# A change to a kernel

A Trainium2 kernel in raw Bass. Each change is traced through the code before it is run; then its result is given, and at the end why.

## The inputs

The reference program's inputs, by name, type and shape:

~~~text
x: float32 [8, 128, 512]
itok_B_2_6: int32 [8]
itok_Bx16_0_63: int32 [8, 16]
itok_B_207_1644: int32 [8]
condB_codebook: float32 [8]
itok_B_3_7: int32 [8]
L0_cond_W_gate: float32 [1376, 512]
L0_cond_W_up: float32 [1376, 512]
L0_cond_W_down: float32 [512, 1376]
L0_cond_A_gate: float32 [1, 16, 16, 512]
L0_cond_B_gate: float32 [1, 16, 1376, 16]
L0_cond_A_up: float32 [1, 16, 16, 512]
L0_cond_B_up: float32 [1, 16, 1376, 16]
L0_cond_A_down: float32 [1, 16, 16, 1376]
L0_cond_B_down: float32 [1, 16, 512, 16]
L1_cond_Wq: float32 [4096, 512]
L1_cond_Wk: float32 [1024, 512]
L1_cond_Wv: float32 [1024, 512]
L1_cond_Wo: float32 [512, 4096]
L1_cond_q_norm_w: float32 [128]
L1_cond_k_norm_w: float32 [128]
L1_cond_k_cache: float32 [64, 32, 8, 128]
L1_cond_v_cache: float32 [64, 32, 8, 128]
L2_cond_weight: float32 [512, 512]
L2_cond_scale_log: float32 [512, 4, 1]
L2_cond_lora_A: float32 [64, 512]
L2_cond_lora_B: float32 [512, 64]
L3_cond_weight: float32 [8, 512, 512]
~~~

## The kernel

This version passes the check below. Parts that the changes do not touch are left out, as marked.

~~~python
from contextlib import ExitStack
import numpy as np
import concourse.bass as bass
from concourse import mybir
F32 = mybir.dt.float32
F32R = mybir.dt.float32r
BF16 = mybir.dt.bfloat16
I32 = mybir.dt.int32
ALU = mybir.AluOpType
ACT = mybir.ActivationFunctionType
AX_X = mybir.AxisListType.X
P = 128
B, T, HID = 8, 128, 512
C = HID // P
F = 1376
FC = 11
FTAIL = F - (FC - 1) * P
RANK = 16
HALF = 4
HT = HALF * T
LR = HALF * RANK
D, HQ, HK = 128, 32, 8
REP = HQ // HK
NPP, PSIZE = 16, 32
L = NPP * PSIZE
LC = L // P
KEYS = L + T
KC = KEYS // P
SPLIT = KEYS // 2
QW = REP * D
QKV = QW + 2 * D
DEPTH = 4
UNITS = HK * B
LORA2 = 64
NCODE = 8
EPS = 1e-06
SCALE = 1.0 / float(np.sqrt(D))
NEG = -1e30
TWO_PI = 6.283185307179586
PI_A = 6.28125
PI_B = float(np.float32(TWO_PI - PI_A).view(np.uint32) & np.uint32(0xFFFFF000))
PI_B = float(np.uint32(PI_B).view(np.float32))
PI_C = float(np.float32(TWO_PI - PI_A - PI_B))
ROUND = 12582912.0
PI_IN = 3.1415925
LOWEST = -3.0e38
class Unit:
    def __init__(self, turn, k):
        self.turn, self.k = turn, k
    def __add__(self, n):
        return Unit(self.turn, self.k + n)
    def exists(self):
        return self.turn is not None or 0 <= self.k < UNITS
    def back(self, n):
        return self.turn is not None or self.k >= n
    def new_head(self):
        return self.k % B == 0 and self.exists() and (self.turn is not None or self.k > 0)
    @property
    def seq(self):
        return self.k % B
    @property
    def head(self):
        return self.k // B if self.turn is None else self.turn + self.k // B
    def count(self, per, n):
        return self.k * per + n if self.turn is None else self.turn * (B * per) + (self.k * per + n)
    def heads(self, per, n):
        return (self.k // B) * per + n if self.turn is None else self.turn * per + ((self.k // B) * per + n)
def run_steps(engine, step):
    for k in range(DEPTH):
        step(Unit(None, k))
    with engine.Fori(0, HK - 1) as turn:
        for k in range(DEPTH, DEPTH + B):
            step(Unit(turn, k))
    for k in range(UNITS - B + DEPTH, UNITS + DEPTH - 1):
        step(Unit(None, k))
def staged(u, kind, c):
    n = c // 2 + 1 + (2 if kind == "out" else 0)
    return u.heads(4 * 16, 16 * n)
def p_slot(u, h):
    return 2 * (u.k % 2) + h if h < 2 else 2 + h
def rows(m):
    return P if m < FC - 1 else FTAIL
def cond_resid_kernel(nc, ins, out):
    ctx = ExitStack()
    with ctx:
        def dram(name, shape):
            return nc.dram_tensor(name, shape, F32, kind="Internal").ap()
        def sem(name):
            return ctx.enter_context(nc.semaphore(name))
        def keep(name, shape, dt=F32):
            return ctx.enter_context(nc.sbuf_tensor(name, shape, dt))
# ... lines 92 to 94 left out
        sc0 = ctx.enter_context(nc.psum_tensor("sc0", [P, 2, 512], F32))
        sc1 = ctx.enter_context(nc.psum_tensor("sc1", [P, 2, 512], F32))
        ring0 = ctx.enter_context(nc.psum_tensor("ring0", [P, 512], F32))
        ring1 = ctx.enter_context(nc.psum_tensor("ring1", [P, 512], F32))
        o_ps = ctx.enter_context(nc.psum_tensor("o_ps", [P, 512], F32))
        proj_ps = ctx.enter_context(nc.psum_tensor("proj_ps", [P, 512], F32))
        score_ps = [sc0, sc1]
        ring = [ring0, ring1]
        gate_ps = [sc0[:, 0, :], sc0[:, 1, :]]
# ... lines 104 to 110 left out
        idx = keep("idx", [1, B * NPP + 2 * B], I32)
        l0 = ExitStack()
        def l0_sb(name, shape, dt=F32):
            return l0.enter_context(nc.sbuf_tensor(name, shape, dt))
        wg = l0_sb("wg", [P, C, F])
        wu = l0_sb("wu", [P, C, F])
        xT0 = l0_sb("xT0", [P, C, HT])
        lbg = l0_sb("lbg", [LR, F])
        lbu = l0_sb("lbu", [LR, F])
# ... lines 120 to 127 left out
        e_sb = l0_sb("e_sb", [P, 2, HT])
        r_sb = l0_sb("r_sb", [P, HT])
# ... lines 130 to 139 left out
        def l1_sb(name, shape, dt=F32):
            return l1.enter_context(nc.sbuf_tensor(name, shape, dt))
# ... lines 142 to 173 left out
        top = l1_sb("top", [P, 8])
        bias = l1_sb("bias", [P, 8])
        total = l1_sb("total", [P, 8])
        inv = l1_sb("inv", [P, 8])
        l1.close()
        l2 = ExitStack()
        def l2_sb(name, shape, dt=F32):
            return l2.enter_context(nc.sbuf_tensor(name, shape, dt))
        w2 = l2_sb("w2", [P, C, HID])
        w3 = l2_sb("w3", [P, 2, C, HID])
        x2T = l2_sb("x2T", [P, 2, C, T])
        x3T = l2_sb("x3T", [P, 2, C, T])
        l2.close()
        names = """idx_in x_in xT_in xT_in2 lbg_in2 lbu_in2 lad_in lbg_in lbu_in lbd_in wd_in l2_in code_in nw_in len_in
        ident_set iota_set blk_set const_set w2_put w2_in w2_ready delta delta_copied scale_exp w2_loaded
        t_gate t_up tb_gate tb_up gate_up exp_g inv_g gated act_set t_down tb_down down x1_added
        step_done ang_ready sin_ready rope_ready mask_ready x1T x1h x1l wqkv_h wqkv_l wo_h wo_l
        q_done kv_done q_copied k_copied q_sq k_sq q_ss k_ss q_var k_var q_pow k_pow
        qcos qsin qrope kcos ksin ksum krope kcT qT knT kch qh knh kcl ql knl
        score max_begun topped biased exped inverted normed_v normed_s pt pth ptl pv
        vh_set vl_set vnh_set vnl_set oh ol y y_added
        x2T_done x2T_copied l2_done x3_added x3T_done x3T_copied l3_done x4_added stored""".split()
        S = {n: sem(n) for n in names}
        w_in = [sem(f"w_in_{n}") for n in range(8)]
        lag_in = [sem(f"lag_in_{n}") for n in range(2)]
# ... lines 199 to 205 left out
        FQ = F // 4
        @block.sync
        def _(sp):
            def load(dst, src, s):
                sp.dma_start(dst, src).then_inc(s, 16)
            load(idx[:, 0:B * NPP], ins["pages"].rearrange("(a b) n -> a (b n)", a=1), S["idx_in"])
            load(idx[:, B * NPP:B * NPP + B], ins["ad0"].rearrange("(a b) -> a b", a=1), S["idx_in"])
            load(idx[:, B * NPP + B:], ins["ad3"].rearrange("(a b) -> a b", a=1), S["idx_in"])
            load(xT0[:, :, :], ins["xT"][:, :, 0:HT], S["xT_in"])
            sp.wait_ge(S["idx_in"], 48)
            def adapter(b):
                return sp.value_load(idx[0:1, B * NPP + b:B * NPP + b + 1], min_val=0, max_val=15)
            def lora_gate_up(hf):
                for j in range(HALF):
                    r = slice(j * RANK, (j + 1) * RANK)
                    a = adapter(hf * HALF + j)
                    load(lag[:, hf, :, r], ins["AgT"][bass.ds(a, 1), :, :, :].rearrange("a p c r -> (a p) c r"), lag_in[hf])
                    load(lau[:, hf, :, r], ins["AuT"][bass.ds(a, 1), :, :, :].rearrange("a p c r -> (a p) c r"), lau_in[hf])
                    if hf == 0:
                        load(lbg[r, :], ins["BgT"][bass.ds(a, 1), :, :].rearrange("a r f -> (a r) f"), S["lbg_in"])
                        load(lbu[r, :], ins["BuT"][bass.ds(a, 1), :, :].rearrange("a r f -> (a r) f"), S["lbu_in"])
            def piece(n):
                load(wg[:, :, n * FQ:(n + 1) * FQ], ins["WgT"][:, :, n * FQ:(n + 1) * FQ], w_in[2 * n])
                load(wu[:, :, n * FQ:(n + 1) * FQ], ins["WuT"][:, :, n * FQ:(n + 1) * FQ], w_in[2 * n + 1])
# ... lines 230 to 251 left out
            def of_head(pages, u):
                v = pages[u.seq, :, :, :].rearrange("(c p) h d -> p c (h d)", p=P)
                return v[:, :, bass.ds(u.head * D, D)]
            def load_k(u):
                if u.turn is None and u.k < B or u.turn is not None:
                    sp.wait_ge(page_in[u.seq], 2 * NPP * 16)
                if u.turn is not None or u.k >= 1:
                    sp.wait_ge(S["kcT"], u.count(1, 0))
                sp.dma_start(k_raw[:, :, :], of_head(k_pages, u)).then_inc(k_load, 16)
            def load_v(u):
                if u.turn is not None or u.k >= 1:
                    sp.wait_ge(S["vl_set"], u.count(1, 0))
                sp.dma_start(v_raw[:, :, :], of_head(v_pages, u)).then_inc(v_load, 16)
            def load_wqkv(u, c):
                sp.dma_start(stage[:, c % 2, :],
                             ins["Wqkv"][bass.ds(u.head, 1), :, c, :].rearrange("a p n -> (a p) n")
                             ).then_inc(stage_in[c % 2], 16)
            def load_wo(u, h):
                sp.dma_start(stage[:, h % 2, 0:HID],
                             ins["WoT"][bass.ds(u.head, 1), :, h, :].rearrange("a p n -> (a p) n")
                             ).then_inc(stage_in[h % 2], 16)
            first = Unit(None, 0)
            sp.wait_ge(S["down"], B)
            sp.wait_ge(S["w2_put"], 16 * C)
            for c in range(2):
# ... lines 277 to 282 left out
            for h in range(REP):
                sp.wait_ge(S["wqkv_l" if h < 2 else "wo_l"], h + 3 if h < 2 else h - 1)
                load_wo(first, h)
            def load_out(u, h):
                if u.new_head():
                    if h < 2:
                        sp.wait_ge(S["wqkv_l"], u.heads(C, h + 3))
                    else:
                        sp.wait_ge(S["wo_l"], u.heads(REP, h - 1))
                    load_wo(u, h)
            def load_in(u, c):
                if u.new_head():
                    if c < 2:
                        sp.wait_ge(S["wo_l"], (u + -1).heads(REP, c + 3))
                    else:
                        sp.wait_ge(S["wqkv_l"], u.heads(C, c - 1))
                    load_wqkv(u, c)
# ... lines 300 to 325 left out
        def _(pool):
# ... lines 327 to 329 left out
            pool.affine_select(out=ident[:, :], in_=ident[:, :], compare_op=ALU.not_equal, fill=1.0,
                               base=0, pattern=[[-1, P]], channel_multiplier=1).then_inc(S["ident_set"], 1)
            v = blk[:, :].rearrange("p (j t) -> p j t", j=HALF)
            pool.wait_ge(S["blk_set"], 1)
            pool.affine_select(out=v, in_=v, compare_op=ALU.is_ge, fill=0.0, base=0,
                               pattern=[[-RANK, HALF], [0, T]], channel_multiplier=1).then_inc(S["blk_set"], 1)
            pool.wait_ge(S["blk_set"], 2)
            pool.affine_select(out=v, in_=v, compare_op=ALU.is_ge, fill=0.0, base=RANK - 1,
                               pattern=[[RANK, HALF], [0, T]], channel_multiplier=-1).then_inc(S["blk_set"], 1)
            pool.memset(half_neg[:, :], -0.5).then_inc(S["const_set"], 1)
            pool.iota(pos_i[:, :], pattern=[[0, B]], base=0, channel_multiplier=1).then_inc(S["iota_set"], 1)
            pool.iota(key_i[:, :], pattern=[[1, L]], base=0, channel_multiplier=0).then_inc(S["iota_set"], 1)
            pool.dma_start(small[:, 0:NCODE], ins["code"].partition_broadcast(P)).then_inc(S["code_in"], 16)
            pool.dma_start(len_i[:, :], ins["lens"].partition_broadcast(P)).then_inc(S["len_in"], 16)
            pool.dma_start(nw[:, 0, :], ins["qw"].partition_broadcast(P)).then_inc(S["nw_in"], 16)
            pool.dma_start(nw[:, 1, :], ins["kw"].partition_broadcast(P)).then_inc(S["nw_in"], 16)
            pool.dma_start(nw[:, 2, 0:D // 2], ins["inv_freq"].partition_broadcast(P)).then_inc(S["nw_in"], 16)
            pool.dma_start(l2b[:, :], ins["lbT"]).then_inc(S["l2_in"], 16)
            pool.dma_start(l2a[:, :], ins["la"]).then_inc(S["l2_in"], 16)
            pool.wait_ge(S["gate_up"], 2 * FC)
            pool.dma_start(xT0[:, :, :], ins["xT"][:, :, HT:]).then_inc(S["xT_in2"], 16)
            pool.wait_ge(S["idx_in"], 48)
            for j in range(HALF):
                r = slice(j * RANK, (j + 1) * RANK)
                n = B * NPP + HALF + j
                a = pool.value_load(idx[0:1, n:n + 1], min_val=0, max_val=15)
                pool.dma_start(lbg[r, :], ins["BgT"][bass.ds(a, 1), :, :].rearrange("a r f -> (a r) f")).then_inc(S["lbg_in2"], 16)
                pool.dma_start(lbu[r, :], ins["BuT"][bass.ds(a, 1), :, :].rearrange("a r f -> (a r) f")).then_inc(S["lbu_in2"], 16)
            pool.wait_ge(S["rope_ready"], 4)
            pool.wait_ge(S["mask_ready"], 1)
            for g in range(C):
                if g:
                    pool.wait_ge(S["w2_put"], 16 * g)
                pool.dma_start(prep[:, 0, :], ins["W2T"][:, g, :]).then_inc(S["w2_in"], 16)
                pool.dma_start(prep[:, 1, :], ins["slT"][g, :].partition_broadcast(P)).then_inc(S["w2_in"], 16)
                pool.wait_ge(S["w2_ready"], g + 1)
                pool.dma_start(w2_dram[:, g, :], prep[:, 0, :]).then_inc(S["w2_put"], 16)
            def split_v(u):
                if not u.exists():
                    return
                pool.wait_ge(S["vh_set"], u.count(1, 1))
                pool.tensor_tensor(vl[:, u.k % 2, :, :], v_raw[:, :, :], vh[:, u.k % 2, :, :].bitcast(F32), ALU.subtract
                                   ).then_inc(S["vl_set"], 1)
            def turn_and_norm(u):
# ... lines 374 to 385 left out
                pool.wait_ge(S["qcos"], u.count(1, 1))
                pool.tensor_tensor(q_cos[:, :], q_cos[:, :], q_sin[:, :], ALU.add).then_inc(S["qrope"], 1)
                pool.wait_ge(S["k_copied"], u.count(1, 1))
                if u.back(1):
# ... lines 390 to 404 left out
            def step(u):
                turn_and_norm(u)
                split_v(u + -1)
# ... lines 408 to 410 left out
        def _(act_e):
            act_e.wait_ge(S["ang_ready"], 2)
            for n in range(2):
                act_e.activation(prep[:, 4 + n, :], prep[:, 2 + n, :], ACT.Sin).then_inc(S["sin_ready"], 1)
            def group_scale(g):
                act_e.wait_ge(S["delta"], g + 1)
                if g:
                    act_e.wait_ge(S["w2_ready"], g)
                act_e.activation(prep[:, 2, :], ring[1][:, :], ACT.Copy).then_inc(S["delta_copied"], 1)
                act_e.wait_ge(S["w2_in"], 32 * (g + 1))
                act_e.activation(prep[:, 1, :], prep[:, 1, :], ACT.Exp).then_inc(S["scale_exp"], 1)
            for hf in range(2):
                for m in range(FC):
                    n = hf * FC + m
                    act_e.wait_ge(S["gate_up"], 2 * n + 1)
                    if n >= 2:
                        act_e.wait_ge(S["act_set"], n - 1)
                    act_e.activation(e_sb[0:rows(m), n % 2, :], gate_ps[n % 2][0:rows(m), :], ACT.Exp,
                                     scale=-1.0).then_inc(S["exp_g"], 1)
                if hf == 0:
                    for g in range(C):
                        group_scale(g)
            for b in range(B):
                act_e.wait_ge(S["x1T"], b + 1)
                act_e.activation(xh[:, b, :, :], ring[b % 2][:, :].rearrange("p (c t) -> p c t", c=C),
                                 ACT.Copy).then_inc(S["x1h"], 1)
            def split_wqkv(u, c):
                if c == 0 and u.back(1):
                    act_e.wait_ge(S["kv_done"], u.count(1, 0))
                act_e.wait_ge(stage_in[c % 2], staged(u, "in", c))
                act_e.activation(wh[:, c, :], stage[:, c % 2, :], ACT.Copy).then_inc(S["wqkv_h"], 1)
            def split_wo(u, h):
                if h == 0 and u.back(1):
                    act_e.wait_ge(S["y"], u.count(1, 0))
                act_e.wait_ge(stage_in[h % 2], staged(u, "out", h))
                act_e.activation(woh[:, h, :], stage[:, h % 2, 0:HID], ACT.Copy).then_inc(S["wo_h"], 1)
            def new_wqkv(u, c):
                if u.new_head():
                    split_wqkv(u, c)
            def new_wo(u, h):
                if u.new_head():
                    split_wo(u, h)
            def exp(u, h):
                if not u.exists():
                    return
                act_e.wait_ge(S["biased"], u.count(REP, h + 1))
                if h == 0 and u.back(1):
                    act_e.wait_ge(S["inverted"], u.count(REP, 0))
                act_e.activation(p_sb[:, p_slot(u, h), :], p_sb[:, p_slot(u, h), :], ACT.Exp, bias=bias[:, h:h + 1],
                                 scale=rstd[:, u.k % 2, h:h + 1], accum_out=total[:, h:h + 1]
                                 ).then_inc(S["exped"], 1)
            def normalise(u, h):
                if not u.exists():
                    return
                act_e.wait_ge(S["inverted"], u.count(REP, h + 1))
                act_e.activation(p_sb[:, p_slot(u, h), :], p_sb[:, p_slot(u, h), :], ACT.Copy,
                                 scale=inv[:, h:h + 1]).then_inc(S["normed_s"], 1)
            def high_pt(u, c):
                if not u.exists():
                    return
                act_e.wait_ge(S["pt"], u.count(KC, c + 1))
                if u.back(1):
                    act_e.wait_ge(S["pv"], u.count(KC, c + 1 - KC))
                act_e.activation(pTh[:, c, :], ring[c % 2][:, :], ACT.Copy).then_inc(S["pth"], 1)
            def high_v(u):
                if not u.exists():
                    return
                act_e.wait_ge(v_load, u.count(16, 16))
                if u.back(2):
                    act_e.wait_ge(S["pv"], (u + -2).count(KC, KC))
                act_e.activation(vh[:, u.k % 2, :, :], v_raw[:, :, :], ACT.Copy).then_inc(S["vh_set"], 1)
            def high_o(u):
                if not u.exists():
                    return
                act_e.wait_ge(S["pv"], u.count(KC, KC))
                if u.back(1):
                    act_e.wait_ge(S["y"], u.count(1, 0))
                act_e.activation(oTh[:, :], o_ps[:, :], ACT.Copy).then_inc(S["oh"], 1)
            def copy_q(u):
                if not u.exists():
                    return
                act_e.wait_ge(S["q_done"], u.count(1, 1))
                if u.back(1):
                    act_e.wait_ge(S["qcos"], u.count(1, 0))
                    act_e.wait_ge(S["qsin"], u.count(2, 0))
                act_e.activation(q_sb[:, :], proj_ps[:, :], ACT.Copy).then_inc(S["q_copied"], 1)
            def square_q(u):
                if not u.exists():
                    return
                act_e.wait_ge(S["q_copied"], u.count(1, 1))
                if u.back(1):
                    act_e.wait_ge(S["q_ss"], u.count(1, 0))
                act_e.activation(sq_q[:, :], q_sb[:, :], ACT.Square).then_inc(S["q_sq"], 1)
            def copy_k(u):
                if not u.exists():
                    return
                act_e.wait_ge(S["kv_done"], u.count(1, 1))
                if u.back(1):
                    act_e.wait_ge(S["kcos"], u.count(1, 0))
                    act_e.wait_ge(S["ksin"], u.count(2, 0))
                act_e.activation(k_sb[:, :], proj_ps[:, 0:D], ACT.Copy).then_inc(S["k_copied"], 1)
            def high_new_v(u):
                if not u.exists():
                    return
                act_e.wait_ge(S["kv_done"], u.count(1, 1))
                if u.back(4):
                    act_e.wait_ge(S["pv"], (u + -4).count(KC, KC))
                act_e.activation(vnh[:, u.k % 4, :], proj_ps[:, D:2 * D], ACT.Copy).then_inc(S["vnh_set"], 1)
            def square_k(u):
                if not u.exists():
                    return
                act_e.wait_ge(S["k_copied"], u.count(1, 1))
                if u.back(1):
                    act_e.wait_ge(S["k_ss"], u.count(1, 0))
                act_e.activation(sq_k[:, :], k_sb[:, :], ACT.Square).then_inc(S["k_sq"], 1)
            def slot_free(u):
                if u.back(2):
                    act_e.wait_ge(S["score"], (u + -2).count(REP, REP))
            def high_cached_k(u):
                if not u.exists():
                    return
                slot_free(u)
                act_e.wait_ge(S["kcT"], u.count(1, 1))
                act_e.activation(kTh[:, u.k % 2, 0:L], ring[1][:, :], ACT.Copy).then_inc(S["kch"], 1)
            def high_q(u):
                if not u.exists():
                    return
                slot_free(u)
                act_e.wait_ge(S["qT"], u.count(1, 1))
                act_e.activation(qTh[:, u.k % 2, :], ring[0][:, :], ACT.Copy).then_inc(S["qh"], 1)
            def high_new_k(u):
                if not u.exists():
                    return
                slot_free(u)
                act_e.wait_ge(S["knT"], u.count(1, 1))
                act_e.activation(kTh[:, u.k % 2, L:KEYS], ring[1][:, 0:T], ACT.Copy).then_inc(S["knh"], 1)
# ... lines 547 to 593 left out
        def _(pe):
            mm = nc.tensor.matmul
            pe.wait_ge(S["ident_set"], 2)
            def delta(g):
                if g:
                    pe.wait_ge(S["delta_copied"], g)
                else:
                    pe.wait_ge(S["l2_in"], 32)
                mm(ring[1][:, :], l2a[:, g * P:(g + 1) * P], l2b[:, :], start=True, stop=True).then_inc(S["delta"], 1)
            for hf in range(2):
                pe.wait_ge(S["xT_in2" if hf else "xT_in"], 16)
                pe.wait_ge(lag_in[hf], 16 * HALF)
                pe.wait_ge(lau_in[hf], 16 * HALF)
                if hf:
                    pe.wait_ge(S["delta_copied"], C)
                    pe.wait_ge(S["tb_down"], 1)
                for n, (la, name) in enumerate(((lag, "t_gate"), (lau, "t_up"))):
                    for c in range(C):
                        i = mm(ring[n][0:LR, :], la[:, hf, c, :], xT0[:, c, :], start=c == 0, stop=c == C - 1)
                    i.then_inc(S[name], 1)
                pe.wait_ge(S["lbg_in2" if hf else "lbg_in"], 16 * HALF)
                pe.wait_ge(S["lbu_in2" if hf else "lbu_in"], 16 * HALF)
                for m in range(FC):
                    n = hf * FC + m
                    fs = slice(m * P, m * P + rows(m))
                    piece = min((m * P + rows(m) - 1) // FQ, 3)
                    for k, (w, lb, bank, ready) in enumerate(((wg, lbg, gate_ps, "tb_gate"), (wu, lbu, up_ps, "tb_up"))):
                        if hf == 0:
                            pe.wait_ge(w_in[2 * piece + k], 16)
                        if n >= 2:
                            pe.wait_ge(S["act_set"], n - 1)
                        for c in range(C):
                            mm(bank[n % 2][0:rows(m), :], w[:, c, fs], xT0[:, c, :], start=c == 0, stop=False)
                        if m == 0:
                            pe.wait_ge(S[ready], hf + 1)
                        mm(bank[n % 2][0:rows(m), :], lb[:, fs], tb[:, k, :], start=False, stop=True
                           ).then_inc(S["gate_up"], 1)
                pe.wait_ge(S["act_set"], FC * (hf + 1))
                pe.wait_ge(S["lad_in"], 32 * B)
                pe.wait_ge(S["tb_gate"], hf + 1)
                for m in range(FC):
                    i = mm(ring[0][0:LR, :], lad[0:rows(m), hf, m, :], act[0:rows(m), m, :], start=m == 0, stop=m == FC - 1)
                i.then_inc(S["t_down"], 1)
                pe.wait_ge(S["wd_in"], 32)
                pe.wait_ge(S["lbd_in"], 16 * B)
                for j in range(HALF):
                    b = hf * HALF + j
                    if b >= 2:
                        pe.wait_ge(S["x1_added"], b - 1)
                    ts = slice(j * T, (j + 1) * T)
                    if hf == 0:
                        delta(j)
                    for m in range(FC):
                        mm(down_ps[b % 2], act[0:rows(m), m, ts], wd[0:rows(m), m, :], start=m == 0, stop=False)
                    if j == 0:
                        pe.wait_ge(S["tb_down"], hf + 1)
                    mm(down_ps[b % 2], tb[:, 2, ts], lbd[:, hf, :], start=False, stop=True).then_inc(S["down"], 1)
            for b in range(B):
                pe.wait_ge(S["x1_added"], b + 1)
                if b >= 2:
                    pe.wait_ge(S["x1l"], b - 1)
# ... lines 655 to 657 left out
            def project(u, cols, width, name):
                b = u.seq
                if cols == 0 and u.turn is None and u.k < B:
                    pe.wait_ge(S["x1l"], b + 1)
                    pe.wait_ge(S["x1h"], b + 1)
                k = 0
                for c in range(C):
                    if cols == 0 and b == 0:
                        pe.wait_ge(S["wqkv_h"], u.heads(C, c + 1))
                        pe.wait_ge(S["wqkv_l"], u.heads(C, c + 1))
# ... lines 668 to 671 left out
            def project_q(u):
                if not u.exists():
                    return
                if u.back(3):
                    pe.wait_ge(S["y_added"], (u + -3).count(1, 1))
                elif u.k >= 1:
                    pe.wait_ge(S["k_copied"], u.count(1, 0))
                    pe.wait_ge(S["vnl_set"], u.count(1, 0))
                else:
                    pe.wait_ge(S["x1_added"], B)
                project(u, 0, QW, "q_done")
            def project_kv(u):
                if not u.exists():
                    return
                pe.wait_ge(S["q_copied"], u.count(1, 1))
                project(u, QW, 2 * D, "kv_done")
# ... lines 688 to 767 left out
            def transpose_queries(u):
                if not u.exists():
                    return
                pe.wait_ge(S["qrope"], u.count(1, 1))
                if u.back(2):
                    pe.wait_ge(S["ptl"], (u + -2).count(KC, 5))
                elif u.k == 1:
                    pe.wait_ge(S["ql"], 1)
                for h in range(REP):
                    i = nc.tensor.transpose(ring[0][:, h * P:(h + 1) * P], q_cos[:, h * P:(h + 1) * P], ident[:, :])
                i.then_inc(S["qT"], 1)
            def transpose_new(u):
                if not u.exists():
                    return
                pe.wait_ge(S["krope"], u.count(1, 1))
                pe.wait_ge(S["kcl"], u.count(1, 1))
                nc.tensor.transpose(ring[1][:, 0:P], k_cos[:, :], ident[:, :]).then_inc(S["knT"], 1)
# ... lines 785 to 806 left out
            def layer3(b):
                pe.wait_ge(w3_load[b % 2], 16 * (b // 2 + 1))
                if b >= 1:
                    pe.wait_ge(S["x4_added"], b)
                for c in range(C):
                    i = mm(down_ps[1], x3T[:, b % 2, c, :], w3[:, b % 2, c, :], start=c == 0, stop=c == C - 1)
                i.then_inc(S["l3_done"], 1)
            def turn_x(b, slot, name, waits):
                for w, v in waits:
                    pe.wait_ge(S[w], v)
                for c in range(C):
                    i = nc.tensor.transpose(ring[slot][:, c * P:(c + 1) * P], x_sb[:, b, c * P:(c + 1) * P], ident[:, :])
                i.then_inc(S[name], 1)
# ... lines 820 to 838 left out
        def _(dve):
            v = nc.vector
            chain = [0]
            def then(ins):
                chain[0] += 1
                ins.then_inc(S["step_done"], 1)
                dve.wait_ge(S["step_done"], chain[0])
# ... lines 846 to 857 left out
            for n, quarter in enumerate((0.0, 0.25)):
# ... lines 859 to 864 left out
                then(v.scalar_tensor_tensor(red, turns, -PI_C, red, ALU.mult, ALU.add))
                then(v.tensor_scalar(red, red, quarter * TWO_PI, PI_IN, ALU.add, ALU.min))
                v.tensor_scalar(red, red, -PI_IN, None, ALU.max).then_inc(S["ang_ready"], 1)
            then(v.tensor_scalar(nw[:, 0, :], nw[:, 0, :], SCALE, None, ALU.mult))
            key = prep[:, 6, :]
            then(v.tensor_copy(key, key_i))
            v.memset(mask[:, :, L:KEYS], 0.0)
            for b in range(B):
# ... lines 873 to 877 left out
            def wide(n, s):
                return nw[:, n, s * 64:(s + 1) * 64].unsqueeze(1).to_broadcast([P, B, 64])
# ... lines 880 to 884 left out
                                       ALU.mult, ALU.mult).then_inc(S["rope_ready"], 1)
            dve.wait_ge(S["code_in"], 16)
            code, cmax, thr = small[:, 0:NCODE], small[:, 33:34], small[:, 8:8 + NCODE - 1]
            then(v.tensor_reduce(cmax, code, AX_X, ALU.max, apply_absolute_value=True))
            then(v.tensor_scalar(cmax, cmax, 1e-8, None, ALU.max))
            then(v.reciprocal(cmax, cmax))
            then(v.tensor_scalar(code, code, cmax, None, ALU.mult))
            then(v.tensor_tensor(thr, small[:, 0:NCODE - 1], small[:, 1:NCODE], ALU.add))
            then(v.tensor_scalar(thr, thr, 0.5, None, ALU.mult))
            def weight2(g):
                w, scale, delta, tmp, norm = (prep[:, n, :] for n in range(5))
                leaf = [prep[:, 5 + n, :] for n in range(4)]
                dve.wait_ge(S["delta_copied"], g + 1)
                dve.wait_ge(S["scale_exp"], g + 1)
                then(v.tensor_scalar(delta, delta, 0.5, None, ALU.mult))
                then(v.tensor_tensor(w, w, delta, ALU.add))
                then(v.reciprocal(tmp, scale))
                then(v.tensor_tensor(norm, w, tmp, ALU.mult))
                for n in range(4):
                    t = thr[:, 2 * n:2 * n + 1]
                    v.tensor_scalar(leaf[n], norm, t, code[:, 2 * n + 1:2 * n + 2], ALU.is_gt, ALU.mult)
                    then(v.tensor_scalar(tmp, norm, t, code[:, 2 * n:2 * n + 1], ALU.is_le, ALU.mult))
                    then(v.tensor_tensor(leaf[n], leaf[n], tmp, ALU.add))
                for t, low, high in ((1, 0, 1), (5, 2, 3), (3, 0, 2)):
                    then(v.tensor_scalar(tmp, norm, thr[:, t:t + 1], None, ALU.is_gt))
                    then(v.copy_predicated(leaf[low], tmp.bitcast(I32), leaf[high]))
                then(v.tensor_tensor(tmp, leaf[0], norm, ALU.subtract))
                then(v.tensor_tensor(tmp, tmp, norm, ALU.add))
                then(v.tensor_tensor(tmp, tmp, scale, ALU.mult))
                v.tensor_tensor(w, tmp, delta, ALU.add).then_inc(S["w2_ready"], 1)
            dve.wait_ge(S["blk_set"], 3)
            for hf in range(2):
                dve.wait_ge(S["t_gate"], hf + 1)
                v.tensor_tensor(tb[:, 0, :], ring[0][0:LR, :], blk[:, :], ALU.mult).then_inc(S["tb_gate"], 1)
                dve.wait_ge(S["t_up"], hf + 1)
                v.tensor_tensor(tb[:, 1, :], ring[1][0:LR, :], blk[:, :], ALU.mult).then_inc(S["tb_up"], 1)
                for m in range(FC):
                    n = hf * FC + m
                    r = rows(m)
                    e = e_sb[0:r, n % 2, :]
                    dve.wait_ge(S["exp_g"], n + 1)
                    v.tensor_scalar(e, e, 1.0, None, ALU.add).then_inc(S["inv_g"], 1)
                    dve.wait_ge(S["inv_g"], 2 * n + 1)
                    v.reciprocal(r_sb[0:r, :], e).then_inc(S["inv_g"], 1)
                    dve.wait_ge(S["inv_g"], 2 * n + 2)
                    v.tensor_tensor(e, gate_ps[n % 2][0:r, :], r_sb[0:r, :], ALU.mult).then_inc(S["gated"], 1)
                    dve.wait_ge(S["gated"], n + 1)
                    dve.wait_ge(S["gate_up"], 2 * n + 2)
                    if m == 0 and hf:
                        dve.wait_ge(S["down"], HALF)
                    v.tensor_tensor(act[0:r, m, :], e, up_ps[n % 2][0:r, :], ALU.mult).then_inc(S["act_set"], 1)
                dve.wait_ge(S["t_down"], hf + 1)
                v.tensor_tensor(tb[:, 2, :], ring[0][0:LR, :], blk[:, :], ALU.mult).then_inc(S["tb_down"], 1)
                if hf == 0:
                    dve.wait_ge(S["x_in"], 16)
                for j in range(HALF):
                    b = hf * HALF + j
                    dve.wait_ge(S["down"], b + 1)
                    v.tensor_tensor(x_sb[:, b, :], x_sb[:, b, :], down_ps[b % 2], ALU.add).then_inc(S["x1_added"], 1)
                    if hf == 0:
                        weight2(j)
            for b in range(B):
                dve.wait_ge(S["x1h"], b + 1)
                v.tensor_tensor(xl[:, b, :, :], ring[b % 2][:, :].rearrange("p (c t) -> p c t", c=C),
                                xh[:, b, :, :].bitcast(F32), ALU.subtract).then_inc(S["x1l"], 1)
            def split_wqkv(u, c):
                dve.wait_ge(S["wqkv_h"], u.heads(C, c + 1))
                v.tensor_tensor(wl[:, c, :], stage[:, c % 2, :], wh[:, c, :].bitcast(F32), ALU.subtract
                                ).then_inc(S["wqkv_l"], 1)
            def split_wo(u, h):
                dve.wait_ge(S["wo_h"], u.heads(REP, h + 1))
                v.tensor_tensor(wol[:, h, :], stage[:, h % 2, 0:HID], woh[:, h, :].bitcast(F32), ALU.subtract
                                ).then_inc(S["wo_l"], 1)
            def new_wqkv(u, c):
                if u.new_head():
                    split_wqkv(u, c)
            def new_wo(u, h):
                if u.new_head():
                    split_wo(u, h)
            def mask_max(u, h):
                if not u.exists():
                    return
                dve.wait_ge(S["score"], u.count(REP, h + 1))
                ago = 2 if h < 2 else 1
                if u.back(ago):
                    dve.wait_ge(S["pt"], (u + -ago).count(KC, KC))
# ... lines 971 to 983 left out
            def invert(u, h):
                if not u.exists():
                    return
                dve.wait_ge(S["exped"], u.count(REP, h + 1))
                if (h == 1 or h == 2) and u.back(1):
                    dve.wait_ge(S["normed_s"], u.count(2, h - 2))
                v.reciprocal(inv[:, h:h + 1], total[:, h:h + 1]).then_inc(S["inverted"], 1)
            def normalise(u, h):
                if not u.exists():
                    return
                dve.wait_ge(S["inverted"], u.count(REP, h + 1))
                v.tensor_scalar(p_sb[:, p_slot(u, h), :], p_sb[:, p_slot(u, h), :], inv[:, h:h + 1], None, ALU.mult
                                ).then_inc(S["normed_v"], 1)
            def low_pt(u, c):
                if not u.exists():
                    return
                dve.wait_ge(S["pth"], u.count(KC, c + 1))
                v.tensor_tensor(pTl[:, c, :], ring[c % 2][:, :], pTh[:, c, :].bitcast(F32), ALU.subtract
                                ).then_inc(S["ptl"], 1)
            def low_o(u):
                if not u.exists():
                    return
                dve.wait_ge(S["oh"], u.count(1, 1))
                v.tensor_tensor(oTl[:, :], o_ps[:, :], oTh[:, :].bitcast(F32), ALU.subtract).then_inc(S["ol"], 1)
            def add_y(u):
                if not u.exists():
                    return
                dve.wait_ge(S["y"], u.count(1, 1))
                v.tensor_tensor(x_sb[:, u.seq, :], x_sb[:, u.seq, :], proj_ps[:, :], ALU.add).then_inc(S["y_added"], 1)
            def cos_q(u):
                if not u.exists():
                    return
                dve.wait_ge(S["q_copied"], u.count(1, 1))
                if u.back(1):
                    dve.wait_ge(S["qT"], u.count(1, 0))
                v.tensor_tensor(q_cos[:, :].rearrange("p (h d) -> p h d", h=REP),
                                q_sb[:, :].rearrange("p (h d) -> p h d", h=REP),
                                rope_tab[:, 0, u.seq, :].unsqueeze(1).to_broadcast([P, REP, D]),
                                ALU.mult).then_inc(S["qcos"], 1)
            def mean_square_q(u):
                if not u.exists():
                    return
                par = u.k % 2
                dve.wait_ge(S["q_sq"], u.count(1, 1))
                if u.back(2):
                    dve.wait_ge(S["q_pow"], u.count(1, -1))
                v.tensor_reduce(var[:, par, 0:REP], sq_q[:, :].rearrange("p (h d) -> p h d", h=REP), AX_X, ALU.add
                                ).then_inc(S["q_ss"], 1)
                dve.wait_ge(S["q_ss"], u.count(1, 1))
                v.tensor_scalar(var[:, par, 0:REP], var[:, par, 0:REP], 1.0 / D, EPS, ALU.mult, ALU.add
                                ).then_inc(S["q_var"], 1)
            def low_cached_k(u):
                if not u.exists():
                    return
                dve.wait_ge(S["kch"], u.count(1, 1))
                v.tensor_tensor(kTl[:, u.k % 2, 0:L], ring[1][:, :], kTh[:, u.k % 2, 0:L].bitcast(F32), ALU.subtract
                                ).then_inc(S["kcl"], 1)
            def cos_k(u):
                if not u.exists():
                    return
                dve.wait_ge(S["k_copied"], u.count(1, 1))
                if u.back(1):
                    dve.wait_ge(S["knT"], u.count(1, 0))
                v.tensor_tensor(k_cos[:, :], k_sb[:, :], rope_tab[:, 2, u.seq, :], ALU.mult).then_inc(S["kcos"], 1)
            def mean_square_k(u):
                if not u.exists():
                    return
                par = u.k % 2
                dve.wait_ge(S["k_sq"], u.count(1, 1))
                if u.back(2):
                    dve.wait_ge(S["k_pow"], u.count(1, -1))
                v.tensor_reduce(var[:, par, REP:REP + 1], sq_k[:, :], AX_X, ALU.add).then_inc(S["k_ss"], 1)
                dve.wait_ge(S["k_ss"], u.count(1, 1))
                v.tensor_scalar(var[:, par, REP:REP + 1], var[:, par, REP:REP + 1], 1.0 / D, EPS, ALU.mult, ALU.add
                                ).then_inc(S["k_var"], 1)
            def low_new_v(u):
                if not u.exists():
                    return
                dve.wait_ge(S["vnh_set"], u.count(1, 1))
                v.tensor_tensor(vnl[:, u.k % 4, :], proj_ps[:, D:2 * D], vnh[:, u.k % 4, :].bitcast(F32), ALU.subtract
                                ).then_inc(S["vnl_set"], 1)
            def sum_k(u):
                if not u.exists():
                    return
                dve.wait_ge(S["ksin"], u.count(2, 2))
                dve.wait_ge(S["kcos"], u.count(1, 1))
                v.tensor_tensor(k_cos[:, :], k_cos[:, :], k_sin[:, :], ALU.add).then_inc(S["ksum"], 1)
            def scale_k(u):
                if not u.exists():
                    return
                dve.wait_ge(S["ksum"], u.count(1, 1))
                dve.wait_ge(S["k_pow"], u.count(1, 1))
                v.tensor_scalar(k_cos[:, :], k_cos[:, :], rstd[:, u.k % 2, REP:REP + 1], None, ALU.mult
                                ).then_inc(S["krope"], 1)
            def low_q(u):
                if not u.exists():
                    return
                dve.wait_ge(S["qh"], u.count(1, 1))
                v.tensor_tensor(qTl[:, u.k % 2, :], ring[0][:, :], qTh[:, u.k % 2, :].bitcast(F32), ALU.subtract
                                ).then_inc(S["ql"], 1)
            def low_new_k(u):
                if not u.exists():
                    return
                dve.wait_ge(S["knh"], u.count(1, 1))
                v.tensor_tensor(kTl[:, u.k % 2, L:KEYS], ring[1][:, 0:T], kTh[:, u.k % 2, L:KEYS].bitcast(F32), ALU.subtract
                                ).then_inc(S["knl"], 1)
# ... lines 1090 to 1130 left out
            def add3(b):
                dve.wait_ge(S["l2_done"], b + 1)
                v.tensor_tensor(x_sb[:, b, :], x_sb[:, b, :], down_ps[0], ALU.add).then_inc(S["x3_added"], 1)
            def add4(b):
                dve.wait_ge(S["l3_done"], b + 1)
                dve.wait_ge(S["x3_added"], b + 1)
                v.tensor_tensor(x_sb[:, b, :], x_sb[:, b, :], down_ps[1], ALU.add).then_inc(S["x4_added"], 1)
            dve.wait_ge(S["y_added"], UNITS)
            for b in range(B):
# ... lines 1140 to 1143 left out
def kernel(**inputs):
# ... lines 1145 to 1149 left out
    def blocks(w):
        *lead, k, n = w.shape
        return _np.moveaxis(w.reshape(*lead, k // P, P, n), -3, -2)
    def lora_in(a):
        return blocks(a[0].transpose(0, 2, 1))
# ... lines 1155 to 1192 left out
    ins = {k[3:]: nc.dram_tensor(k, a.shape, _mybir.dt.from_np(a.dtype), kind="ExternalInput").ap()
           for k, a in arrays.items()}
    out = nc.dram_tensor("out", (B, T, HID), F32, kind="ExternalOutput").ap()
# ... lines 1196 to 1199 left out
~~~

## The check

Each version is built for the chip and then run in the instruction-level simulator with its race detector on. The run must end, and the outputs must be finite and agree with the reference within bounds. A version can fail by a data race, a semaphore race, a deadlock, NaN or inf, wrong values, a read of memory that it has not written, or a refusal by the build. The simulator fills memory that was never written with NaN and refuses most reads of bytes that still belong to an earlier tile.

## Change 1, to the kernel above

~~~diff
--- before.py
+++ after.py
@@ -186,7 +186,7 @@
         l2.close()
         names = """idx_in x_in xT_in xT_in2 lbg_in2 lbu_in2 lad_in lbg_in lbu_in lbd_in wd_in l2_in code_in nw_in len_in
         ident_set iota_set blk_set const_set w2_put w2_in w2_ready delta delta_copied scale_exp w2_loaded
-        t_gate t_up tb_gate tb_up gate_up exp_g inv_g gated act_set t_down tb_down down x1_added
+        t_gate t_up tb_gate tb_up gate_up exp_g ln_g sigmoid gated act_set t_down tb_down down x1_added
         step_done ang_ready sin_ready rope_ready mask_ready x1T x1h x1l wqkv_h wqkv_l wo_h wo_l
         q_done kv_done q_copied k_copied q_sq k_sq q_ss k_ss q_var k_var q_pow k_pow
         qcos qsin qrope kcos ksin ksum krope kcT qT knT kch qh knh kcl ql knl
@@ -346,18 +346,21 @@
             pool.dma_start(nw[:, 2, 0:D // 2], ins["inv_freq"].partition_broadcast(P)).then_inc(S["nw_in"], 16)
             pool.dma_start(l2b[:, :], ins["lbT"]).then_inc(S["l2_in"], 16)
             pool.dma_start(l2a[:, :], ins["la"]).then_inc(S["l2_in"], 16)
-            pool.wait_ge(S["gate_up"], 2 * FC)
-            pool.dma_start(xT0[:, :, :], ins["xT"][:, :, HT:]).then_inc(S["xT_in2"], 16)
-            pool.wait_ge(S["idx_in"], 48)
-            for j in range(HALF):
-                r = slice(j * RANK, (j + 1) * RANK)
-                n = B * NPP + HALF + j
-                a = pool.value_load(idx[0:1, n:n + 1], min_val=0, max_val=15)
-                pool.dma_start(lbg[r, :], ins["BgT"][bass.ds(a, 1), :, :].rearrange("a r f -> (a r) f")).then_inc(S["lbg_in2"], 16)
-                pool.dma_start(lbu[r, :], ins["BuT"][bass.ds(a, 1), :, :].rearrange("a r f -> (a r) f")).then_inc(S["lbu_in2"], 16)
+            def second_half():
+                pool.wait_ge(S["gate_up"], 2 * FC)
+                pool.dma_start(xT0[:, :, :], ins["xT"][:, :, HT:]).then_inc(S["xT_in2"], 16)
+                pool.wait_ge(S["idx_in"], 48)
+                for j in range(HALF):
+                    r = slice(j * RANK, (j + 1) * RANK)
+                    n = B * NPP + HALF + j
+                    a = pool.value_load(idx[0:1, n:n + 1], min_val=0, max_val=15)
+                    pool.dma_start(lbg[r, :], ins["BgT"][bass.ds(a, 1), :, :].rearrange("a r f -> (a r) f")).then_inc(S["lbg_in2"], 16)
+                    pool.dma_start(lbu[r, :], ins["BuT"][bass.ds(a, 1), :, :].rearrange("a r f -> (a r) f")).then_inc(S["lbu_in2"], 16)
             pool.wait_ge(S["rope_ready"], 4)
             pool.wait_ge(S["mask_ready"], 1)
             for g in range(C):
+                if g == 2:
+                    second_half()
                 if g:
                     pool.wait_ge(S["w2_put"], 16 * g)
                 pool.dma_start(prep[:, 0, :], ins["W2T"][:, g, :]).then_inc(S["w2_in"], 16)
@@ -425,11 +428,14 @@
                     act_e.wait_ge(S["gate_up"], 2 * n + 1)
                     if n >= 2:
                         act_e.wait_ge(S["act_set"], n - 1)
-                    act_e.activation(e_sb[0:rows(m), n % 2, :], gate_ps[n % 2][0:rows(m), :], ACT.Exp,
-                                     scale=-1.0).then_inc(S["exp_g"], 1)
-                if hf == 0:
-                    for g in range(C):
-                        group_scale(g)
+                    e = e_sb[0:rows(m), n % 2, :]
+                    act_e.activation(e, gate_ps[n % 2][0:rows(m), :], ACT.Exp, scale=-1.0).then_inc(S["exp_g"], 1)
+                    act_e.wait_ge(S["exp_g"], n + 1)
+                    act_e.activation(e, e, ACT.Ln, bias=1.0).then_inc(S["ln_g"], 1)
+                    act_e.wait_ge(S["ln_g"], n + 1)
+                    act_e.activation(e, e, ACT.Exp, scale=-1.0).then_inc(S["sigmoid"], 1)
+                    if n >= 2 and (n - 2) % 4 == 0 and (n - 2) // 4 < C:
+                        group_scale((n - 2) // 4)
             for b in range(B):
                 act_e.wait_ge(S["x1T"], b + 1)
                 act_e.activation(xh[:, b, :, :], ring[b % 2][:, :].rearrange("p (c t) -> p c t", c=C),
@@ -605,7 +611,7 @@
                 pe.wait_ge(lag_in[hf], 16 * HALF)
                 pe.wait_ge(lau_in[hf], 16 * HALF)
                 if hf:
-                    pe.wait_ge(S["delta_copied"], C)
+                    pe.wait_ge(S["delta_copied"], 3)
                     pe.wait_ge(S["tb_down"], 1)
                 for n, (la, name) in enumerate(((lag, "t_gate"), (lau, "t_up"))):
                     for c in range(C):
@@ -628,6 +634,10 @@
                             pe.wait_ge(S[ready], hf + 1)
                         mm(bank[n % 2][0:rows(m), :], lb[:, fs], tb[:, k, :], start=False, stop=True
                            ).then_inc(S["gate_up"], 1)
+                    if n % 4 == 1 and n // 4 < C:
+                        if n == 1:
+                            pe.wait_ge(S["tb_up"], 1)
+                        delta(n // 4)
                 pe.wait_ge(S["act_set"], FC * (hf + 1))
                 pe.wait_ge(S["lad_in"], 32 * B)
                 pe.wait_ge(S["tb_gate"], hf + 1)
@@ -641,8 +651,6 @@
                     if b >= 2:
                         pe.wait_ge(S["x1_added"], b - 1)
                     ts = slice(j * T, (j + 1) * T)
-                    if hf == 0:
-                        delta(j)
                     for m in range(FC):
                         mm(down_ps[b % 2], act[0:rows(m), m, ts], wd[0:rows(m), m, :], start=m == 0, stop=False)
                     if j == 0:
@@ -891,27 +899,30 @@
             then(v.tensor_scalar(code, code, cmax, None, ALU.mult))
             then(v.tensor_tensor(thr, small[:, 0:NCODE - 1], small[:, 1:NCODE], ALU.add))
             then(v.tensor_scalar(thr, thr, 0.5, None, ALU.mult))
-            def weight2(g):
+            def weight2(g, part):
                 w, scale, delta, tmp, norm = (prep[:, n, :] for n in range(5))
                 leaf = [prep[:, 5 + n, :] for n in range(4)]
-                dve.wait_ge(S["delta_copied"], g + 1)
-                dve.wait_ge(S["scale_exp"], g + 1)
-                then(v.tensor_scalar(delta, delta, 0.5, None, ALU.mult))
-                then(v.tensor_tensor(w, w, delta, ALU.add))
-                then(v.reciprocal(tmp, scale))
-                then(v.tensor_tensor(norm, w, tmp, ALU.mult))
-                for n in range(4):
-                    t = thr[:, 2 * n:2 * n + 1]
-                    v.tensor_scalar(leaf[n], norm, t, code[:, 2 * n + 1:2 * n + 2], ALU.is_gt, ALU.mult)
-                    then(v.tensor_scalar(tmp, norm, t, code[:, 2 * n:2 * n + 1], ALU.is_le, ALU.mult))
-                    then(v.tensor_tensor(leaf[n], leaf[n], tmp, ALU.add))
-                for t, low, high in ((1, 0, 1), (5, 2, 3), (3, 0, 2)):
-                    then(v.tensor_scalar(tmp, norm, thr[:, t:t + 1], None, ALU.is_gt))
-                    then(v.copy_predicated(leaf[low], tmp.bitcast(I32), leaf[high]))
-                then(v.tensor_tensor(tmp, leaf[0], norm, ALU.subtract))
-                then(v.tensor_tensor(tmp, tmp, norm, ALU.add))
-                then(v.tensor_tensor(tmp, tmp, scale, ALU.mult))
-                v.tensor_tensor(w, tmp, delta, ALU.add).then_inc(S["w2_ready"], 1)
+                if part == 0:
+                    dve.wait_ge(S["delta_copied"], g + 1)
+                    dve.wait_ge(S["scale_exp"], g + 1)
+                    then(v.tensor_scalar(delta, delta, 0.5, None, ALU.mult))
+                    then(v.tensor_tensor(w, w, delta, ALU.add))
+                    then(v.reciprocal(tmp, scale))
+                    then(v.tensor_tensor(norm, w, tmp, ALU.mult))
+                elif part < 3:
+                    for n in (2 * part - 2, 2 * part - 1):
+                        t = thr[:, 2 * n:2 * n + 1]
+                        v.tensor_scalar(leaf[n], norm, t, code[:, 2 * n + 1:2 * n + 2], ALU.is_gt, ALU.mult)
+                        then(v.tensor_scalar(tmp, norm, t, code[:, 2 * n:2 * n + 1], ALU.is_le, ALU.mult))
+                        then(v.tensor_tensor(leaf[n], leaf[n], tmp, ALU.add))
+                else:
+                    for t, low, high in ((1, 0, 1), (5, 2, 3), (3, 0, 2)):
+                        then(v.tensor_scalar(tmp, norm, thr[:, t:t + 1], None, ALU.is_gt))
+                        then(v.copy_predicated(leaf[low], tmp.bitcast(I32), leaf[high]))
+                    then(v.tensor_tensor(tmp, leaf[0], norm, ALU.subtract))
+                    then(v.tensor_tensor(tmp, tmp, norm, ALU.add))
+                    then(v.tensor_tensor(tmp, tmp, scale, ALU.mult))
+                    v.tensor_tensor(w, tmp, delta, ALU.add).then_inc(S["w2_ready"], 1)
             dve.wait_ge(S["blk_set"], 3)
             for hf in range(2):
                 dve.wait_ge(S["t_gate"], hf + 1)
@@ -922,17 +933,15 @@
                     n = hf * FC + m
                     r = rows(m)
                     e = e_sb[0:r, n % 2, :]
-                    dve.wait_ge(S["exp_g"], n + 1)
-                    v.tensor_scalar(e, e, 1.0, None, ALU.add).then_inc(S["inv_g"], 1)
-                    dve.wait_ge(S["inv_g"], 2 * n + 1)
-                    v.reciprocal(r_sb[0:r, :], e).then_inc(S["inv_g"], 1)
-                    dve.wait_ge(S["inv_g"], 2 * n + 2)
-                    v.tensor_tensor(e, gate_ps[n % 2][0:r, :], r_sb[0:r, :], ALU.mult).then_inc(S["gated"], 1)
+                    dve.wait_ge(S["sigmoid"], n + 1)
+                    v.tensor_tensor(e, gate_ps[n % 2][0:r, :], e, ALU.mult).then_inc(S["gated"], 1)
                     dve.wait_ge(S["gated"], n + 1)
                     dve.wait_ge(S["gate_up"], 2 * n + 2)
                     if m == 0 and hf:
                         dve.wait_ge(S["down"], HALF)
                     v.tensor_tensor(act[0:r, m, :], e, up_ps[n % 2][0:r, :], ALU.mult).then_inc(S["act_set"], 1)
+                    if 3 <= n < 3 + 4 * C:
+                        weight2((n - 3) // 4, (n - 3) % 4)
                 dve.wait_ge(S["t_down"], hf + 1)
                 v.tensor_tensor(tb[:, 2, :], ring[0][0:LR, :], blk[:, :], ALU.mult).then_inc(S["tb_down"], 1)
                 if hf == 0:
@@ -941,8 +950,6 @@
                     b = hf * HALF + j
                     dve.wait_ge(S["down"], b + 1)
                     v.tensor_tensor(x_sb[:, b, :], x_sb[:, b, :], down_ps[b % 2], ALU.add).then_inc(S["x1_added"], 1)
-                    if hf == 0:
-                        weight2(j)
             for b in range(B):
                 dve.wait_ge(S["x1h"], b + 1)
                 v.tensor_tensor(xl[:, b, :, :], ring[b % 2][:, :].rearrange("p (c t) -> p c t", c=C),
~~~

### Trace

1. The hunks in order.
 - Names: `inv_g` goes; `ln_g` and `sigmoid` come, one semaphore more.
 - Pool: the reload of `xT0`, `lbg`, `lbu` moves into `second_half()`, called at `g == 2` of the w2 loop.
 - ACT: each tile runs Exp, Ln(bias 1.0), Exp(-1) in place on `e_sb`; `group_scale` runs at n = 2, 6, 10, 14.
 - PE: hf=1 waits `delta_copied` 3 instead of 4; `delta` on `ring[1]` runs at n = 1, 5, 9, 13 and leaves the down loop.
 - DVE: `weight2` has four parts, at n = 3..18; the gate uses `sigmoid` without add and reciprocal; the old call goes.

2. Names. `inv_g` was waited only by the three DVE lines that are removed, among printed lines. `ln_g` and `sigmoid` are incremented and waited under these names. The named list has over a hundred entries; this adds one more, and some semaphores are left out.

3. Is the ACT chain ordered on itself? Exp increments `exp_g` to n+1, `act_e.wait_ge(S["exp_g"], n + 1)` precedes Ln, and `ln_g` n+1 precedes the last Exp. Each read after write has its own wait. Slot reuse: at n=2 slot 0 is rewritten after `act_set` 1, which DVE raises on the final multiply of n=0, its last read of that slot. At n=21 the wait is 20, that is tile 19 in the same slot 1. Ordered.

4. Does DVE use e properly? It waits `sigmoid` n+1, multiplies `gate_ps[n % 2]` by e into e, waits `gated` n+1, then multiplies by `up_ps`. Each instruction has one PSUM input, as required. PE refills the gate and up banks for n+2 only after `act_set` n+1, later than both reads. At m=10 the rows are 0:96 in all three ACT operations and in both DVE ones, so nothing unwritten is read.

5. The mathematics: exp(-ln(1+exp(-g))) is 1/(1+exp(-g)). A large negative g gives a large exp, and the last Exp tends to 0, as the reciprocal did. The Trainium skill's ScalarE page gives `func(scale*in+bias)` with bias as an immediate or a pointer, so Ln with bias 1.0 is a legal form. How the builder materialises a nonzero float bias is not printed. Its page has a set holding both exp and ln, and says the compiler places table loads. Accuracy is a few hundred ULP at worst for exp, near 1e-5 relative.

6. `ring[1]` in hf=0. t_up writes it; DVE reads it for `tb_up` 1. At m=0, k=1 PE already waits `tb_up` 1, and n=1 repeats the wait before `delta(0)`. ACT copies it at n=2 after `delta` 1. `delta(1)` at n=5 waits `delta_copied` 1, `delta(2)` at n=9 waits 2. No write meets a read.

7. `ring[1]` in hf=1. Is 3 enough where 4 stood? Only three deltas have been issued by then; 3 covers the ACT read of `delta(2)`, so t_up may write. `delta(3)` at n=13 must follow the DVE read for `tb_up` 2, and `if n == 1` does not apply there. At n=11, m=0, PE executed `pe.wait_ge(S[ready], hf + 1)` with `tb_up` 2, earlier in its own stream. That wait orders it.

8. The later reuse of `ring[1]` by x1T no longer has PE waiting for `delta_copied` 4. DVE waits 4 at n=15 before `weight2(3, 0)`, then raises `act_set` up to 22, and PE waits `act_set` 22 before the hf=1 down work. The ACT copy therefore precedes every x1T transpose.

9. Can the new interleaving lock? Group 0: PE `delta(0)` at n=1; ACT at n=2, after its `sigmoid` 3, copies and waits `w2_in` 32. Pool supplies it after `rope_ready` 4 and `mask_ready` 1, both from DVE setup. The ACT Sins that feed that setup stand first on ACT. DVE runs parts 0..3 at n=3..6. `w2_ready` 1 follows `act_set` 7.

10. Group 1: ACT at n=6 waits `delta` 2 from PE n=5 and `w2_ready` 1 from DVE n=6. DVE n=6 needs `sigmoid` 7, which ACT issued before `group_scale(1)`, and `gate_up` 14, which PE raises with only `act_set` 5. No cycle. `w2_in` 64 comes from Pool after `w2_put` 16.

11. Group 2: ACT at n=10 needs `delta` 3 (PE n=9), `w2_ready` 2 (DVE n=10, needing `sigmoid` 11 already issued), then `w2_in` 96. Pool first runs `second_half`, waiting `gate_up` 22. PE reaches 22 at n=10 needing `act_set` 9 and `delta_copied` 2. Both come from earlier tiles, so Pool continues.

12. PE enters hf=1 with `xT_in2` 16 from Pool and `delta_copied` 3, which ACT gives before its `w2_in` wait. DVE at n=11 waits `scale_exp` 3, which Pool's g=2 load feeds. Group 3: ACT n=14 needs `delta` 4 from PE n=13, whose own wait is `delta_copied` 3; `w2_ready` 3 comes at DVE n=14 after `sigmoid` 15. Parts run at n=15..18 and `w2_ready` 4 frees Pool. The guards stop n=17 and n=18 from starting a fifth group. The chain advances.

13. Does the moved reload still respect its readers? `gate_up` 22 is the last hf=0 matmul on `lbu`; PE matmuls complete in program order by the skill's TensorE page, so `xT0`, `lbg`, `lbu` are all read. PE waits `xT_in2`, and `lbg_in2` and `lbu_in2` at 64, before use. `idx_in` 48 still precedes `value_load`.

14. `prep` now is written earlier: ACT copies into `prep[:, 2, :]` at n=2. Setup reads of that buffer end with the Sin, on ACT itself; ACT waits `act_set` 1, which DVE issues after its whole setup, and `ang_ready` 2 closes DVE's writes. Lines 873 to 884 are partly left out, but they stand before that point on DVE.

15. Between `weight2` parts, do w, scale, delta, tmp, norm and leaf survive? Pool reloads `prep` 0 and 1 only after `w2_ready` g+1 and the put; ACT rewrites 2 only after `w2_ready` g. Tile work between parts touches `e_sb`, `act` and, between n=10 and 11, `tb` and `x_sb`. Every part ends in `then` or `w2_ready`, and the pairs n=(0,1), (2,3) cover all leaves.

16. End of the phase: SP still waits `down` B and `w2_put` 64 before staging. The `x1_added` loop keeps its `x_in` and `down` waits without `weight2`.

17. Weighing: no fault found on any schedule. The riskiest new access is `delta(3)` writing `ring[1]` at n=13, closed by the m=0 wait for `tb_up` at `hf + 1`. What remains uncertain is the builder's treatment of `bias=1.0` and the unseen lines. The forecast is a pass.

Verdict before the run: it passes the check (chance of passing: 85 in 100).

### Result

The version passed the check.

## Why change 1 passed

A near version deadlocked:

~~~text
DeadlockException: Deadlock detected!
simulate(): machine quiescent with 27 timeline(s) still parked — deadlock:
  Core 0: PL waits for PE, PE waits for DVE, DVE waits for ACT, ACT waits for PL.
  The program has branches, so an instruction said to be still to come may never run.
  Core 0: PL is stuck at I-2703 (DMACopy, kernel.py:350): gate_up (Sem130) is 10 and must be >= 22. PE I-4688 (Matmult, kernel.py:632) would add 1, but comes 4 instructions after I-4684, where PE is stuck; 33 more instructions would add to it.
[cut]
~~~

From that version to this one:

~~~diff
--- before.py
+++ after.py
@@ -347,16 +347,19 @@
             pool.dma_start(l2b[:, :], ins["lbT"]).then_inc(S["l2_in"], 16)
             pool.dma_start(l2a[:, :], ins["la"]).then_inc(S["l2_in"], 16)
-            pool.wait_ge(S["gate_up"], 2 * FC)
-            pool.dma_start(xT0[:, :, :], ins["xT"][:, :, HT:]).then_inc(S["xT_in2"], 16)
-            pool.wait_ge(S["idx_in"], 48)
-            for j in range(HALF):
-                r = slice(j * RANK, (j + 1) * RANK)
-                n = B * NPP + HALF + j
-                a = pool.value_load(idx[0:1, n:n + 1], min_val=0, max_val=15)
-                pool.dma_start(lbg[r, :], ins["BgT"][bass.ds(a, 1), :, :].rearrange("a r f -> (a r) f")).then_inc(S["lbg_in2"], 16)
-                pool.dma_start(lbu[r, :], ins["BuT"][bass.ds(a, 1), :, :].rearrange("a r f -> (a r) f")).then_inc(S["lbu_in2"], 16)
+            def second_half():
+                pool.wait_ge(S["gate_up"], 2 * FC)
+                pool.dma_start(xT0[:, :, :], ins["xT"][:, :, HT:]).then_inc(S["xT_in2"], 16)
+                pool.wait_ge(S["idx_in"], 48)
+                for j in range(HALF):
+                    r = slice(j * RANK, (j + 1) * RANK)
+                    n = B * NPP + HALF + j
+                    a = pool.value_load(idx[0:1, n:n + 1], min_val=0, max_val=15)
+                    pool.dma_start(lbg[r, :], ins["BgT"][bass.ds(a, 1), :, :].rearrange("a r f -> (a r) f")).then_inc(S["lbg_in2"], 16)
+                    pool.dma_start(lbu[r, :], ins["BuT"][bass.ds(a, 1), :, :].rearrange("a r f -> (a r) f")).then_inc(S["lbu_in2"], 16)
             pool.wait_ge(S["rope_ready"], 4)
             pool.wait_ge(S["mask_ready"], 1)
             for g in range(C):
+                if g == 2:
+                    second_half()
                 if g:
                     pool.wait_ge(S["w2_put"], 16 * g)
~~~

What decides the case is where Pool waits for `gate_up` 22, a rule that comes from the code's own waits.

In the near version, `pool.wait_ge(S["gate_up"], 2 * FC)` stood ahead of the whole w2 loop. ACT's `group_scale(0)`, now inside the tile loop at n=2, waits `w2_in` 32, which Pool had not yet issued. ACT stops with `sigmoid` at 3, DVE stops at n=3 with `act_set` at 3, and PE at n=5 waits `act_set` 4. PE has finished n=0 to 4, so `gate_up` is 10, as the message prints; the cycle PL, PE, DVE, ACT agrees.

In the kernel before the change the same early wait was safe: `group_scale` ran after all eleven hf=0 tiles, so no `gate_up` increment of hf=0 depended on work that Pool issues after that wait.

The line that keeps this version right is `if g == 2:` before `second_half()`. Groups 0 and 1 are loaded first, so ACT passes n=2 and n=6. PE's n=10 then needs only `act_set` 9 and, from `delta(2)`, `delta_copied` 2. `group_scale(2)` comes after `sigmoid` 11.

By the code, calling it at g=1 would starve `group_scale(1)`. At g=3, Pool would wait `w2_ready` 3 first, from tile n=14 of hf=1, which needs `xT_in2` (both not run).

On a chip. No chip run of this version is shown, and a pass in the simulator leaves that open.

The trace in hindsight. The forecast was right. Steps 9 to 12 decided it; step 11 names the decisive order, Pool running `second_half` at group 2 with PE able to reach `gate_up` 22.

Step 2 is false in a detail: "waited only by the three DVE lines". The removed code has two `inv_g` waits, at `2 * n + 1` and `2 * n + 2`. Step 10's "with only `act_set` 5" leaves out `delta_copied` 1, for which `delta(1)` at n=5 waits; ACT gives it at n=2, so the conclusion stands.

Step 14 rests on setup lines partly left out. Step 5 left the builder's handling of `bias=1.0` open. The pass settles that doubt for the build and simulator, together with accuracy within the check's bounds.

To carry over. When work is moved into an earlier loop on one engine, check whether the queue that feeds it is parked on a wait that the same loop must satisfy, and find the window of positions where that wait can stand.
